# Masked graph attention over partial row sums: ordering of the first row block's loads and of the mean-of-h step between the row-block passes

A Trainium2 kernel in raw Bass, reviewed for correctness before it was run.

## The reference

~~~python
import numpy as np
import jax
import jax.numpy as jnp
def _softmax(x, axis=-1):
    return jax.nn.softmax(x, axis=axis)
def _gelu(x):
    return jax.nn.gelu(x, approximate=True)
def _silu(x):
    return jax.nn.silu(x)
def _sigmoid(x):
    return jax.nn.sigmoid(x)
def _layernorm(x, axis=-1, eps=1e-5):
    m = jnp.mean(x, axis=axis, keepdims=True)
    v = jnp.var(x, axis=axis, keepdims=True)
    return (x - m) / jnp.sqrt(v + eps)
def _scatter_add(tgt, idx, src, axis=0):
    return tgt.at[idx].add(src)
def _segment_sum(src, seg, n):
    return jax.ops.segment_sum(src, seg, n)
kernel_name = 'mk_adj_preln_d1_adj_256_915fe2'
def setup_inputs(seed: int = 0):
    np.random.seed(seed)
    _w = jnp.asarray
    def _rec_inputs():
        import jax
        import jax.numpy as jnp
        _gk = jax.random.key(seed)
        x = -0.0005207 + 1.001 * jax.random.normal(jax.random.fold_in(_gk, 1), (8192, 256), jnp.float32)
        _w = (1.0 + jnp.arange(8192, dtype=jnp.float32)) ** -0.5
        _w = _w / _w.mean()
        _pij = jnp.clip(0.00195312 * _w[:, None] * _w[None, :], 0.0, 1.0)
        _a = jax.random.uniform(jax.random.fold_in(_gk, 2), (8192, 8192)) < _pij
        adj = _a.astype(jnp.int32)
        return x, adj
    x, adj = _rec_inputs()
    def _L0_gnn_setup():
        import jax, jax.numpy as jnp
        import numpy as np
        N, D = (8192, 256)
        NEG_BIG = -9000000000000000.0
        key = jax.random.key(seed)
        k1, k2, k3 = jax.random.split(key, 3)
        h = jax.random.normal(k1, (N, D), dtype=jnp.float32)
        adj = jax.random.randint(k2, (N, N), 0, 2, dtype=jnp.int32)
        bound = np.sqrt(6.0 / (2 * D + 1)).astype(np.float32)
        a = jax.random.uniform(k3, (2 * D, 1), dtype=jnp.float32, minval=-bound, maxval=bound)
        return {'h': h, 'adj': adj, 'a': a}
    _L0_gnn_all = _L0_gnn_setup()
    _L0_gnn_in = {k: v for k, v in _L0_gnn_all.items() if k in ('a', )}
    del _L0_gnn_all
    return {
        "x": x,
        "adj": adj,
        "L0_gnn_a": _L0_gnn_in["a"],
    }
def reference(x, adj, L0_gnn_a):
    import jax
    import jax.numpy as jnp
    def _L0_gnn_ref(h, adj, a):
        import jax, jax.numpy as jnp
        import numpy as np
        N, D = (8192, 256)
        NEG_BIG = -9000000000000000.0
        d = h.shape[1]
        h1 = h @ a[:d]
        h2 = h @ a[d:]
        e = jax.nn.leaky_relu(h1 + h2.T, negative_slope=0.01)
        attention = jnp.where(adj > 0, e, NEG_BIG)
        attention = jax.nn.softmax(attention, axis=1)
        return attention @ h
    h = jnp.maximum(_layernorm(x, axis=-1), 0.0)
    x = x + _L0_gnn_ref(h, adj, L0_gnn_a)
    return x
_drawn_inputs = setup_inputs
def setup_inputs(seed=0):
    import zlib
    import numpy as np
    out = dict(_drawn_inputs(seed))
    spreads = {}
    factors = {}
    for name, (base, spread) in spreads.items():
        noise = np.random.default_rng([zlib.crc32(name.encode()), seed]).standard_normal(out[name].shape)
        drawn = base * np.exp(spread * noise) if base else spread * noise
        out[name] = jnp.asarray(drawn.astype(out[name].dtype))
    for name, factor in factors.items():
        out[name] = (out[name] * factor).astype(out[name].dtype)
    return out
~~~

## The kernel before

This version deadlocked:

~~~text
DeadlockException: Deadlock detected!
simulate(): machine quiescent with 40 timeline(s) still parked — deadlock:
  core 0 I-1455: parked on SemWait { wait: SyncWait { sync_type: semaphore, id: 139, ant_name: Some("rstd_ready"), wait_mode: sem_ge_imm, wait_value: Some(4), wait_reg: None }, receive_overhead_ns: 4 }
  core 0 I-3442: parked on SemWait { wait: SyncWait { sync_type: semaphore, id: 105, ant_name: Some("x_odd_loaded"), wait_mode: sem_ge_imm, wait_value: Some(32), wait_reg: None }, receive_overhead_ns: 11 }
  core 0 I-5548: parked on DeviceAcquire { device: Engine { engine: PE, component: WAIT_STAGE }, role: OTHER, parts: DeviceParts { mask: 65535, mode: 0 } }
  core 0 I-5548: parked on SemWait { wait: SyncWait { sync_type: semaphore, id: 124, ant_name: Some("lo_ready"), wait_mode: sem_ge_imm, wait_value: Some(3), wait_reg: None }, receive_overhead_ns: 29 }
  core 0 I-5549: parked on DeviceAcquire { device: Engine { engine: PE, component: WAIT_STAGE }, role: OTHER, parts: DeviceParts { mask: 65535, mode: 0 } }
  core 0 I-5550: parked on DeviceAcquire { device: Engine { engine: PE, component: WAIT_STAGE }, role: OTHER, parts: DeviceParts { mask: 65535, mode: 0 } }
  core 0 I-5551: parked on DeviceAcquire { device: Engine { engine: PE, component: WAIT_STAGE }, role: OTHER, parts: DeviceParts { mask: 65535, mode: 0 } }
  core 0 I-5552: parked on DeviceAcquire { device: Engine { engine: PE, component: WAIT_STAGE }, role: OTHER, parts: DeviceParts { mask: 65535, mode: 0 } }
[cut]
~~~

~~~python
import concourse.bass as bass
from concourse import mybir
from contextlib import ExitStack
from collections import namedtuple
Visit = namedtuple("Visit", "v n0 b c0 full prev pb f pa make made nxt head tail")
def masked_graph_attention(nc, x, adj, a, out):
    f32, f32r, i32, i8 = mybir.dt.float32, mybir.dt.float32r, mybir.dt.int32, mybir.dt.int8
    f8 = mybir.dt.float8e5
    ALU = mybir.AluOpType
    ACT = mybir.ActivationFunctionType
    ds = bass.ds
    P = 128
    N, D = x.shape
    G = 4
    BLK = P * G
    NB = N // BLK
    NT = N // P
    CI, PI = 2, 4
    NTOT = NB * NB // CI
    PAIR = 2 * BLK
    WC = D + 2
    HL, LL = 4, 2
    TAIL = 6
    EPS = 1e-5
    SLOPE = 0.01
    HEADROOM = 35.0
    Q = NB // 4
    SH = NB // 2
    NPART = 3 * SH
    NFIN = 2 * SH
    WIDE = NB // CI
    x_w = x.rearrange("(c p e) d -> c p e d", p=P, e=G)
    x_t = x.rearrange("(b t p) d -> b p t d", p=P, t=G)
    out_t = out.rearrange("(b t p) d -> b p t d", p=P, t=G)
    adj_v = adj.rearrange("(b t p) j -> b p t j", p=P, t=G)
    a_row = a.rearrange("k o -> o k")
    part = nc.dram_tensor("part_sums", (SH, P, G, WC), f32, kind="Internal").ap()
    r_dram = nc.dram_tensor("r_rows", (NB, BLK), f32, kind="Internal").ap()
    r_cols = r_dram.rearrange("c (p e) -> c p e", e=G)
    ctx = ExitStack()
    with ctx:
        def sb(name, shape, dt):
            return ctx.enter_context(nc.sbuf_tensor(name, shape, dt))
        def pb(name, shape, dt):
            return ctx.enter_context(nc.psum_tensor(name, shape, dt))
        def sem(name):
            return ctx.enter_context(nc.semaphore(name))
        h_hi = sb("h_hi", [P, NT, WC], f32r)
        h_lo = sb("h_lo", [P, NT, D], f32r)
        adj_in = sb("adj_in", [P, CI, G, BLK], i32)
        mask8 = sb("mask8", [P, CI, G, BLK], f8)
        x_last = adj_in[:, 0, 0:2, :].rearrange("p u j -> p (u j)").bitcast(f32).rearrange("p (e d) -> p e d", e=G)
        mask_words = mask8[:, :, :, :].rearrange("p c t j -> p (c t j)").bitcast(f32).rearrange(
            "p (c t w) -> p c t w", c=CI, t=G)
        W = sb("W", [P, 2, PAIR], f32)
        w_hi = sb("w_hi", [P, HL, PAIR], f32r)
        w_lo = sb("w_lo", [P, LL, PAIR], f32r)
        r_rep = sb("r_rep", [P, 2, BLK], f32)
        ident = sb("ident", [P, P], f32)
        ones = sb("ones", [P, P], f32)
        xb = sb("xb", [P, G, D], f32)
        xo = sb("xo", [P, G, WC], f32)
        hq = sb("hq", [P, G, D], f32)
        hb = sb("hb", [P, G, D], f32)
        stage = sb("stage", [P, G, WC], f32)
        hsum = sb("hsum", [P, D], f32)
        hmean, hshare = hb[:, 0, :], hb[:, 1, :]
        x_bufs = [xb[:, :, :], xo[:, :, 0:D]]
        h_bufs = [hb[:, :, :], stage[:, :, 0:D]]
        prior = xo[:, :, :]
        r_all = sb("r_all", [P, NT], f32)
        g_all = sb("g_all", [P, NT], f32)
        q4 = sb("q4", [P, CI, G], f32)
        bst = sb("bst", [P, CI, G, 6], f32)
        mv = sb("mv", [P, CI, G, 2], f32)
        rstd = sb("rstd", [P, CI, G], f32)
        nmean = sb("nmean", [P, G], f32)
        shift = sb("shift", [P, CI, G], f32)
        zeros = sb("zeros", [P, G], f32)
        mhalf = sb("mhalf", [P, G], f32)
        h12 = sb("h12", [P, CI, 2, G], f32)
        anorm = sb("anorm", [P, 2], f32)
        nshift = sb("nshift", [P, 2], f32)
        nn = sb("nn", [P, 1], f32)
        dsum = sb("dsum", [P, G], f32)
        eps = sb("eps", [P, G], f32)
        half = sb("half", [P, 2], f32)
        zrow = sb("zrow", [P, G], f32)
        den = sb("den", [P, G], f32)
        rinv = sb("rinv", [P, G], f32)
        acc = pb("acc", [P, G, 512], f32)
        T = pb("T", [P, CI, BLK], f32)
        T8 = T[:, :, :].rearrange("p c w -> p (c w)").bitcast(i8).rearrange("p (c i e) -> p c e i", c=CI, e=G)
        a_ps = pb("a_ps", [P, 2 * D], f32)
        hs_ps = pb("hs_ps", [P, 512], f32)
        hs_acc = hs_ps[:, 0:D]
        r_first = acc[:, G - 1, :]
        s_a = sem("a_loaded")
        s_aps = sem("a_in_psum")
        s_adj = [sem(f"adj_loaded{i}") for i in range(CI)]
        s_x = [sem("x_even_loaded"), sem("x_odd_loaded")]
        s_xres = sem("x_rows_of_block_loaded")
        s_xlast = sem("x_of_last_block_loaded")
        s_tail = sem("last_block_step")
        s_rd = sem("r_stored")
        s_rr = sem("r_rep_loaded")
        s_r0 = sem("r_rep_first_ready")
        s_lay = sem("r_first_laid_out")
        s_const = sem("constants_ready")
        s_pool = sem("pool_step")
        s_mask = sem("mask_ready")
        s_gate = sem("convert_gate")
        s_pgate = sem("scale_gate")
        s_lgate = sem("load_gate")
        s_hq = sem("h_scaled")
        s_vgate = sem("aggregate_gate")
        s_T = sem("mask_transposed")
        s_w = sem("w_ready")
        s_hi = sem("hi_ready")
        s_lo = sem("lo_ready")
        s_used = sem("pair_used")
        s_acc = sem("acc_done")
        s_free = sem("acc_evacuated")
        s_part = sem("part_stored")
        s_prior = sem("prior_part_loaded")
        s_add = sem("prior_part_added")
        s_den = sem("den_step")
        s_rinv = sem("rinv_ready")
        s_fin = sem("finish_step")
        s_y = sem("rows_normalised")
        s_o = sem("out_ready")
        s_out = sem("out_stored")
        s_bn = sem("bn_done")
        s_st = sem("stats_ready")
        s_rs = sem("rstd_ready")
        s_z = sem("normed_tiles")
        s_dot = sem("row_sums_done")
        s_ex = sem("exps_ready")
        s_hsum = sem("h_summed_by_tensor")
        s_hs = sem("h_summed_by_pool")
        s_hm = sem("h_total_ready")
        s_hh = sem("h_hi_ready")
        s_hl = sem("h_lo_ready")
        s_ns = sem("nshift_ready")
        s_mean = sem("h_mean_ready")
        block = ctx.enter_context(nc.Block())
        def run(eng, steps, between):
            def visit(V):
                if V.full:
                    steps(V, V.n0, 0, True, False)
                    with eng.Fori(1, WIDE - 1) as it:
                        steps(V, V.n0 + it, it * CI, False, False)
                    steps(V, V.n0 + WIDE - 1, NB - CI, False, True)
                else:
                    steps(V, V.n0, V.c0, True, False)
                    steps(V, V.n0 + 1, V.c0 + CI, False, True)
            def quarter(v, q, prev, make=False, made=False, nxt=None, head=False, turn=False):
                visit(Visit(v=v, n0=2 * v, b=v - SH * q, c0=Q * q, full=False, prev=prev,
                            pb=SH - 1 if turn else v - 1 - SH * q, f=None,
                            pa=v - SH - 1, make=v + 3 if make else None,
                            made=v + 2 if made else None, nxt=v + 1 - SH * q if nxt is None else nxt,
                            head=head, tail=False))
            def finals(m, prev):
                n0 = 2 * NPART + (2 + WIDE) * m
                visit(Visit(v=NPART + 2 * m, n0=n0, b=m, c0=NB - Q, full=False, prev=prev, pb=m + SH - 1, f=2 * m - 1,
                            pa=2 * SH - 1, make=None, made=None, nxt=m + SH,
                            head=False, tail=False))
                tail = isinstance(m, int) and m == SH - 1
                visit(Visit(v=NPART + 2 * m + 1, n0=n0 + 2, b=m + SH, c0=0, full=True, prev="rest", pb=m, f=2 * m,
                            pa=2 * SH + m, make=None, made=None, nxt=None if tail else m + 1,
                            head=False, tail=tail))
            quarter(0, 0, None, head=True)
            quarter(1, 0, "first", make=True)
            with eng.Fori(2, SH - 1) as v:
                quarter(v, 0, "first", make=True, made=True)
            quarter(SH - 1, 0, "first", make=True, made=True, nxt=0)
            quarter(SH, 1, "first", make=True, made=True, turn=True)
            with eng.Fori(SH + 1, NB - 3) as v:
                quarter(v, 1, "added", make=True, made=True)
            quarter(NB - 3, 1, "added", made=True)
            between()
            quarter(NB - 2, 1, "added")
            quarter(NB - 1, 1, "added", nxt=0)
            quarter(2 * SH, 2, "added", turn=True)
            with eng.Fori(2 * SH + 1, NPART - 1) as v:
                quarter(v, 2, "added")
            quarter(NPART - 1, 2, "added", nxt=0)
            finals(0, "added")
            with eng.Fori(1, SH - 1) as m:
                finals(m, "full")
            finals(SH - 1, "full")
        @block.sync
        def _(sp):
            def load_x(c, parity, wait):
                if wait:
                    sp.wait_ge(s_z, G * (c - 1))
                sp.dma_start(x_bufs[parity], x_w[c]).then_inc(s_x[parity], 16)
            def load_more_x(c):
                sp.wait_ge(s_z, G * c)
                sp.sem_inc(s_lgate, 1)
                sp.dma_start(x_bufs[0], x_w[c]).then_inc(s_x[0], 16)
            def load_adj(b, c, n, kc, wait):
                if wait:
                    sp.wait_ge(s_mask, n * CI + kc - 1)
                    sp.sem_inc(s_lgate, 1)
                sp.dma_start(adj_in[:, kc, :, :], adj_v[b, :, :, ds(c * BLK, BLK)]).then_inc(s_adj[kc], 16)
            def load_r(V):
                if V.head:
                    sp.wait_ge(s_aps, 1)
                    sp.wait_ge(s_dot, 2 * G * Q + 2)
                    sp.wait_ge(s_rd, 16 * 2)
                else:
                    sp.wait_ge(s_rd, 16 * (V.nxt + 1))
                    sp.sem_inc(s_lgate, 1)
                    sp.wait_ge(s_w, PI * V.n0)
                    sp.sem_inc(s_lgate, 1)
                    sp.wait_ge(s_rr, 16 * V.v)
                sp.sem_inc(s_lgate, 1)
                sp.dma_start(r_rep[:, (V.v + 1) % 2, :], r_dram[ds(V.nxt, 1), :].partition_broadcast(P)).then_inc(
                    s_rr, 16)
            def steps(V, n, c, first, last):
                if V.head and first:
                    load_x(0, 0, False)
                    sp.dma_start(r_rep[:, 1, :], a_row.partition_broadcast(P)).then_inc(s_a, 16)
                    load_x(1, 1, False)
                for kc in range(CI):
                    if V.head and not first:
                        load_x(c + kc, kc, True)
                    load_adj(V.b, c + kc, n, kc, not (V.head and first))
                    if V.make is not None and first and kc == 0:
                        load_more_x(V.make)
                    if V.nxt is not None and last and kc == 0:
                        load_r(V)
            run(sp, steps, lambda: None)
            sp.wait_ge(s_mask, NTOT * CI - 1)
            sp.dma_start(x_last, x_t[NB - 1]).then_inc(s_xlast, 16)
            for t in range(G):
                sp.wait_ge(s_tail, TAIL * (t + 1))
                sp.dma_start(out_t[NB - 1][:, t, :], x_last[:, t, :]).then_inc(s_out, 16)
            sp.wait_ge(s_out, 16 * (NFIN - 1 + G))
        @block.gpsimd
        def _(pool):
            nc.gpsimd.memset(ident[:], 0.0).then_inc(s_pool, 1)
            nc.gpsimd.memset(ones[:], 1.0)
            nc.gpsimd.memset(mhalf[:], -0.5)
            nc.gpsimd.memset(half[:], 0.5)
            nc.gpsimd.memset(eps[:], EPS)
            nc.gpsimd.memset(zeros[:], 0.0)
            nc.gpsimd.memset(hsum[:], 0.0).then_inc(s_hs, 1)
            pool.wait_ge(s_pool, 1)
            nc.gpsimd.affine_select(out=ident[:], in_=ident[:], compare_op=ALU.not_equal, fill=1.0, base=0,
                                    pattern=[[-1, P]], channel_multiplier=1).then_inc(s_const, 1)
            pool.wait_ge(s_const, 1)
            pool.wait_ge(s_dot, 2)
            nc.gpsimd.tensor_tensor(nshift[:], anorm[:], half[:], ALU.pow).then_inc(s_pool, 1)
            pool.wait_ge(s_pool, 2)
            nc.gpsimd.tensor_scalar(anorm[:], nshift[:], -float(D) ** 0.5, HEADROOM,
                                    ALU.mult, ALU.add).then_inc(s_pool, 1)
            pool.wait_ge(s_pool, 3)
            nc.gpsimd.tensor_scalar(nn[:], anorm[:, 0:1], anorm[:, 1:2], 0.0, ALU.min, ALU.min).then_inc(s_ns, 1)
            def norm(c, parity):
                pool.wait_ge(s_st, c + 1)
                if not isinstance(c, int) or c > 1:
                    pool.wait_ge(s_z, G * (c - 1) if isinstance(c, int) and c < Q else G * c)
                nc.gpsimd.tensor_tensor(rstd[:, parity, :], mv[:, parity, :, 1], eps[:], ALU.add).then_inc(s_pool, 1)
                if not isinstance(c, int) or c > 0:
                    pool.wait_ge(s_rs, c)
                nc.gpsimd.tensor_tensor(nmean[:], zeros[:], mv[:, parity, :, 0], ALU.subtract)
                pool.wait_ge(s_pool, 2 * c + 4)
                nc.gpsimd.tensor_tensor(rstd[:, parity, :], rstd[:, parity, :], mhalf[:], ALU.pow).then_inc(s_pool, 1)
                pool.wait_ge(s_pool, 2 * c + 5)
                nc.gpsimd.tensor_tensor(shift[:, parity, :], nmean[:], rstd[:, parity, :], ALU.mult).then_inc(s_rs, 1)
            def scale_h(c, parity):
                h = h_bufs[parity]
                pool.wait_ge(s_z, G * (c + 1))
                pool.wait_ge(s_ex, c + 1)
                if not isinstance(c, int) or c > 0:
                    pool.wait_ge(s_hl, c)
                pool.sem_inc(s_pgate, 1)
                for e in range(G):
                    last = nc.gpsimd.tensor_scalar(hq[:, e, :], h[:, e, :], q4[:, parity, e:e + 1], 1.0,
                                                   ALU.mult, ALU.mult)
                last.then_inc(s_hq, 1)
            def sum_rows(c):
                for e in range(G):
                    pool.wait_ge(s_hs, G * (c - Q) + e + 1)
                    nc.gpsimd.tensor_tensor(hsum[:], hsum[:], hb[:, e, :], ALU.add).then_inc(s_hs, 1)
            def rest_h(c, parity):
                pool.wait_ge(s_hh, c + 1)
                pool.wait_ge(s_hq, c + 1)
                tiles = ds(G * c, G)
                nc.gpsimd.tensor_tensor(h_lo[:, tiles, 0:D], hq[:, :, :], h_hi[:, tiles, 0:D].bitcast(f32),
                                        ALU.subtract)
                nc.gpsimd.tensor_tensor(h_hi[:, tiles, D + 1:WC],
                                        q4[:, parity, :].rearrange("p (e o) -> p e o", o=1),
                                        h_hi[:, tiles, D:D + 1].bitcast(f32), ALU.subtract).then_inc(s_hl, 1)
            def add_prior(V):
                pool.wait_ge(s_prior, 16 * (V.pa + 1))
                pool.wait_ge(s_free, G * V.v)
                nc.gpsimd.tensor_tensor(stage[:, :, :], stage[:, :, :], prior, ALU.add).then_inc(s_add, 1)
            def finish(f, t):
                i = G * f + t
                if t == 0:
                    pool.wait_ge(s_xres, 16 * (f + 1))
                pool.wait_ge(s_y, i + 1)
                nc.gpsimd.tensor_tensor(xb[:, t, :], xb[:, t, :], stage[:, t, 0:D], ALU.add).then_inc(s_fin, 1)
                pool.wait_ge(s_fin, i + 1)
                nc.gpsimd.tensor_tensor(xb[:, t, :], xb[:, t, :], hshare, ALU.add).then_inc(s_o, 1)
            def steps(V, n, c, first, last):
                if V.head and first:
                    norm(0, 0)
                    norm(1, 1)
                    scale_h(0, 0)
                    rest_h(0, 0)
                if V.head:
                    for kc in range(CI):
                        if c + kc + 2 < Q:
                            norm(c + kc + 2, kc)
                        if c + kc + 1 < Q:
                            scale_h(c + kc + 1, (kc + 1) % CI)
                            rest_h(c + kc + 1, (kc + 1) % CI)
                if V.made is not None and first:
                    scale_h(V.made, 0)
                    sum_rows(V.made)
                if V.prev in ("added", "rest") and first:
                    add_prior(V)
                if V.make is not None and first:
                    norm(V.make, 0)
                if V.made is not None and first:
                    rest_h(V.made, 0)
                if V.prev in ("full", "rest") and last:
                    for t in range(G):
                        finish(V.f, t)
            run(pool, steps, lambda: None)
        @block.scalar
        def _(act):
            def h_rows(c, parity, tiles):
                h = h_bufs[parity]
                xs = x_bufs[parity]
                if 0 in tiles:
                    act.wait_ge(s_rs, c + 1)
                    if isinstance(c, int) and c < Q:
                        if c > 1:
                            act.wait_ge(s_hl, c - 1)
                            act.wait_ge(s_hsum, c - 1)
                    else:
                        act.wait_ge(s_hl, c)
                        if isinstance(c, int) and c == Q:
                            act.wait_ge(s_hsum, Q)
                for e in tiles:
                    nc.scalar.activation(h[:, e, :], xs[:, e, :], ACT.Relu, bias=shift[:, parity, e:e + 1],
                                         scale=rstd[:, parity, e:e + 1]).then_inc(s_z, 1)
            def exps(c, parity):
                k = ds(G * c, G)
                act.wait_ge(s_dot, 2 * G * (c + 1) + 2)
                if isinstance(c, int) and c < Q:
                    if c == 0:
                        act.wait_ge(s_ns, 1)
                    if c > 1:
                        act.wait_ge(s_hl, c - 1)
                else:
                    act.wait_ge(s_hl, c)
                nc.scalar.activation(r_all[:, k], h12[:, parity, 0, :], ACT.Exp, bias=nn[:], scale=1.0 - SLOPE)
                nc.scalar.activation(g_all[:, k], h12[:, parity, 1, :], ACT.Exp, bias=nn[:], scale=SLOPE - 1.0)
                nc.scalar.activation(q4[:, parity, :], h12[:, parity, 1, :], ACT.Exp, bias=nn[:]).then_inc(s_ex, 1)
            def store_r(c):
                act.wait_ge(s_ex, c + 1)
                if not isinstance(c, int) or c > 0:
                    act.wait_ge(s_rd, 16 * c)
                act.dma_start(r_cols[c], r_all[:, ds(G * c, G)]).then_inc(s_rd, 16)
            def round_h(c, parity, tiles):
                h = h_bufs[parity]
                if 0 in tiles:
                    act.wait_ge(s_z, G * (c + 1))
                    act.wait_ge(s_ex, c + 1)
                for e in tiles:
                    nc.scalar.activation(h_hi[:, ds(G * c + e, 1), 0:D], h[:, e:e + 1, :], ACT.Copy,
                                         scale=q4[:, parity, e:e + 1])
                if G - 1 in tiles:
                    nc.scalar.activation(h_hi[:, ds(G * c, G), D:D + 1],
                                         q4[:, parity, :].rearrange("p (e o) -> p e o", o=1), ACT.Copy).then_inc(s_hh, 1)
            def convert(n, kc, wait):
                act.wait_ge(s_adj[kc], 16 * (n + 1))
                if wait:
                    act.wait_ge(s_T, n * CI + kc - 1)
                act.sem_inc(s_gate, 1)
                nc.scalar.activation(mask8[:, kc, :, :].rearrange("p t j -> p (t j)"),
                                     adj_in[:, kc, :, :].rearrange("p t j -> p (t j)"),
                                     ACT.Sign, bias=mhalf[:, 0:1], scale=1.0, saturate=False).then_inc(s_mask, 1)
            def round_w(g, k, wait):
                act.wait_ge(s_w, g + 1)
                if wait:
                    act.wait_ge(s_used, g + 1 - HL)
                nc.scalar.activation(w_hi[:, k % HL, :], W[:, k % 2, :], ACT.Relu).then_inc(s_hi, 1)
            def evacuate(V):
                if V.prev in ("first", "added"):
                    if isinstance(V.v, int) and V.v == 1:
                        act.wait_ge(s_hl, Q)
                        act.wait_ge(s_hsum, Q)
                    else:
                        act.wait_ge(s_part, 16 * (V.v - 1))
                elif isinstance(V.f, int) and V.f == 0:
                    act.wait_ge(s_part, 16 * NPART)
                else:
                    act.wait_ge(s_o, G * V.f)
                for t in range(G):
                    if t < G - 1:
                        act.wait_ge(s_acc, (G - 1) * (V.v - 1) + t + 1)
                    else:
                        act.wait_ge(s_used, PI * V.n0)
                    nc.scalar.activation(stage[:, t, :], acc[:, t, 0:WC], ACT.Copy).then_inc(s_free, 1)
            def store_part(V):
                if V.prev == "first":
                    act.wait_ge(s_free, G * V.v)
                    act.dma_start(part[V.pb], stage[:, :, :]).then_inc(s_part, 16)
                else:
                    act.wait_ge(s_add, V.pa + 1)
                    act.dma_start(part[V.pb], stage[:, :, :]).then_inc(s_part, 16)
            def load_prior(V):
                if isinstance(V.pa, int) and V.pa == 0:
                    act.wait_ge(s_z, G * Q)
                else:
                    act.wait_ge(s_add, V.pa)
                act.wait_ge(s_part, 16 * (V.pa + 1))
                act.dma_start(prior, part[V.pb]).then_inc(s_prior, 16)
            def load_x_again(V):
                if isinstance(V.f, int) and V.f == 0:
                    act.wait_ge(s_z, G * NB)
                else:
                    act.wait_ge(s_out, 16 * V.f)
                act.dma_start(xb[:, :, :], x_t[V.pb]).then_inc(s_xres, 16)
            def normalise(f, t):
                i = G * f + t
                if t == 0:
                    act.wait_ge(s_rinv, f + 1)
                if not isinstance(f, int) or i > 0:
                    act.wait_ge(s_o, i)
                nc.scalar.activation(stage[:, t, 0:D], stage[:, t, 0:D], ACT.Copy, scale=rinv[:, t:t + 1])
                nc.scalar.activation(hshare, hmean, ACT.Copy, scale=zrow[:, t:t + 1]).then_inc(s_y, 1)
            def store_out(V):
                act.wait_ge(s_o, G * (V.f + 1))
                act.dma_start(out_t[V.pb], xb[:, :, :]).then_inc(s_out, 16)
            def start_step(V, c, k):
                kc = k // 2
                if k % 2 == 0 and c + 2 < Q:
                    h_rows(c + 2, kc, range(G))
                if k % 2 == 1 and c + 1 < Q:
                    exps(c + 1, (kc + 1) % CI)
                    round_h(c + 1, (kc + 1) % CI, range(G))
                    store_r(c + 1)
            def side_work(V, k):
                if V.made is not None:
                    if k == 0:
                        round_h(V.made, 0, [0, 1])
                    if k == 2:
                        round_h(V.made, 0, [2, 3])
                        store_r(V.made)
                if V.prev is not None:
                    if k == 1:
                        evacuate(V)
                if V.make is not None:
                    if k == 3:
                        h_rows(V.make, 0, [0, 1])
                    if k == 4:
                        h_rows(V.make, 0, [2, 3])
                    if k == 7:
                        exps(V.make, 0)
                if V.prev in ("first", "added") and k == 4:
                    store_part(V)
                if V.prev in ("added", "rest") and k == 0:
                    load_prior(V)
                if V.prev in ("full", "rest"):
                    if k == 2:
                        load_x_again(V)
                    if k == 4:
                        normalise(V.f, 0)
                    if k == 5:
                        normalise(V.f, 1)
                    if k == 6:
                        normalise(V.f, 2)
                        normalise(V.f, 3)
                    if k == 7:
                        store_out(V)
            def steps(V, n, c, first, last):
                if V.head and first:
                    act.wait_ge(s_a, 16)
                    nc.scalar.activation(a_ps[:, :], r_rep[:, 1, :], ACT.Copy).then_inc(s_aps, 1)
                    act.wait_ge(s_const, 1)
                    convert(0, 0, False)
                    h_rows(0, 0, range(G))
                    h_rows(1, 1, range(G))
                    exps(0, 0)
                    act.wait_ge(s_lay, 1)
                    nc.scalar.activation(r_rep[:, 0, :], r_first, ACT.Copy).then_inc(s_r0, 1)
                    round_h(0, 0, range(G))
                    store_r(0)
                for k in range(PI):
                    kc = k // 2
                    if k % 2 == 0 and not (V.tail and last and kc == 1):
                        convert(n + (kc + 1) // CI, (kc + 1) % CI, not (V.head and first and kc == 0))
                    round_w(n * PI + k, k, not (V.head and first))
                    if V.head:
                        start_step(V, c + kc, k)
                    if first:
                        side_work(V, k)
                    if last:
                        side_work(V, PI + k)
            def mean():
                act.wait_ge(s_hm, 1)
                act.wait_ge(s_hl, NB)
                nc.scalar.activation(hmean, hs_acc, ACT.Copy, scale=1.0 / N).then_inc(s_mean, 1)
            run(act, steps, mean)
        @block.vector
        def _(dve):
            def stats(c, parity, loaded, tiles):
                xs = x_bufs[parity]
                if 0 in tiles:
                    dve.wait_ge(s_x[parity], 16 * loaded)
                    if not isinstance(c, int) or c > 1:
                        dve.wait_ge(s_rs, c - 1 if isinstance(c, int) and c < Q else c)
                for e in tiles:
                    last = nc.vector.bn_stats(bst[:, parity, e, :], xs[:, e, :])
                if G - 1 in tiles:
                    last.then_inc(s_bn, 1)
                    dve.wait_ge(s_bn, c + 1)
                    dve.sem_inc(s_vgate, 1)
                    for e in range(G):
                        last = nc.vector.bn_aggr(mv[:, parity, e, :], bst[:, parity, e, :])
                    last.then_inc(s_st, 1)
            def scores(c, parity, tiles):
                h = h_bufs[parity]
                early = isinstance(c, int) and c < Q
                out = [r_rep[:, 1, 0:D], r_rep[:, 1, D:2 * D]] if early else [xo[:, 0, 0:D], xo[:, 1, 0:D]]
                if 0 in tiles:
                    if early:
                        if c > 1:
                            dve.wait_ge(s_ex, c - 1)
                    else:
                        dve.wait_ge(s_ex, c)
                for e in tiles:
                    dve.wait_ge(s_z, G * c + e + 1)
                    for j in range(2):
                        dve.wait_ge(s_dot, 2 * G * c + 2 * e + j + 1)
                        nc.vector.scalar_tensor_tensor(out[j], h[:, e, :], 1.0, a_ps[:, j * D:(j + 1) * D],
                                                       ALU.mult, ALU.mult, accum_out=h12[:, parity, j, e:e + 1]
                                                       ).then_inc(s_dot, 1)
            def weights(V, c, c_tot, g, k, wait):
                dve.wait_ge(s_T, c_tot + 1)
                if wait:
                    dve.wait_ge(s_lo, g - 1)
                for u in range(2):
                    e = 2 * (k % 2) + u
                    last = nc.vector.scalar_tensor_tensor(W[:, k % 2, u * BLK:(u + 1) * BLK], r_rep[:, V.v % 2, :],
                                                          g_all[:, ds(G * c + e, 1)], T8[:, k // 2, e, :],
                                                          ALU.max, ALU.mult)
                last.then_inc(s_w, 1)
            def subtract(g, k, wait):
                dve.wait_ge(s_hi, g + 1)
                if wait:
                    dve.wait_ge(s_used, g + 1 - LL)
                nc.vector.scalar_tensor_tensor(w_lo[:, k % LL, :], W[:, k % 2, :], 0.0, w_hi[:, k % HL, :].bitcast(f32),
                                               ALU.max, ALU.subtract).then_inc(s_lo, 1)
            def denominators(V):
                if V.prev == "rest":
                    dve.wait_ge(s_add, V.pa + 1)
                else:
                    dve.wait_ge(s_free, G * V.v)
                f = V.f
                if not isinstance(f, int) or f > 0:
                    dve.wait_ge(s_y, G * f)
                nc.vector.tensor_tensor(dsum[:], stage[:, :, D], stage[:, :, D + 1], ALU.add).then_inc(s_den, 1)
                dve.wait_ge(s_den, 3 * f + 1)
                nc.vector.tensor_scalar(zrow[:], dsum[:], 0.0, None, ALU.is_equal).then_inc(s_den, 1)
                dve.wait_ge(s_den, 3 * f + 2)
                nc.vector.tensor_tensor(den[:], zrow[:], dsum[:], ALU.add).then_inc(s_den, 1)
                dve.wait_ge(s_den, 3 * f + 3)
                nc.vector.reciprocal(rinv[:], den[:]).then_inc(s_rinv, 1)
            dve.wait_ge(s_a, 16)
            for j in range(2):
                nc.vector.scalar_tensor_tensor(stage[:, j, 0:D], r_rep[:, 1, j * D:(j + 1) * D], 1.0,
                                               r_rep[:, 1, j * D:(j + 1) * D], ALU.mult, ALU.mult,
                                               accum_out=anorm[:, j:j + 1]).then_inc(s_dot, 1)
            stats(0, 0, 1, range(G))
            stats(1, 1, 1, range(G))
            dve.wait_ge(s_aps, 1)
            scores(0, 0, range(G))
            dve.wait_ge(s_r0, 1)
            def side_work(V, k):
                if V.make is not None:
                    if k == 1:
                        stats(V.make, 0, V.make - 1, [0, 1])
                    if k == 2:
                        stats(V.make, 0, V.make - 1, [2, 3])
                    if k >= 4:
                        scores(V.make, 0, [k - 4])
                if V.prev in ("full", "rest") and k == 4:
                    denominators(V)
            def steps(V, n, c, first, last):
                if first and not V.head:
                    dve.wait_ge(s_rr, 16 * V.v)
                for k in range(PI):
                    kc = k // 2
                    g = n * PI + k
                    if V.head:
                        m = c + kc
                        dve.wait_ge(s_ex, m + 1)
                        weights(V, m, n * CI + kc, g, k, not (first and k < 2))
                        if k % 2 == 0 and m + 2 < Q:
                            stats(m + 2, kc, m // 2 + 2, range(G))
                        if m + 1 < Q:
                            scores(m + 1, (kc + 1) % CI, [0, 1] if k % 2 == 0 else [2, 3])
                        subtract(g, k, not (first and k < LL))
                    else:
                        if not (isinstance(V.v, int) and V.v == 1 and first and k < 2):
                            subtract(g - 2, (k + 2) % 4, True)
                        weights(V, c + kc, n * CI + kc, g, k, True)
                    if first:
                        side_work(V, k)
                    if last:
                        side_work(V, PI + k)
            run(dve, steps, lambda: None)
            for k in range(2, 4):
                subtract(NTOT * PI - 4 + k, k, True)
            dve.wait_ge(s_xlast, 16)
            dve.wait_ge(s_mean, 1)
            dve.wait_ge(s_y, G * (NFIN - 1))
            for t in range(G):
                if t < G - 1:
                    dve.wait_ge(s_acc, (G - 1) * (NPART + NFIN - 1) + t + 1)
                else:
                    dve.wait_ge(s_used, NTOT * PI)
                col = slice(t, t + 1)
                nc.vector.tensor_scalar(dsum[:, col], acc[:, t, D:D + 1], acc[:, t, D + 1:WC], None,
                                        ALU.add).then_inc(s_tail, 1)
                dve.wait_ge(s_tail, TAIL * t + 1)
                nc.vector.tensor_scalar(zrow[:, col], dsum[:, col], 0.0, None, ALU.is_equal).then_inc(s_tail, 1)
                dve.wait_ge(s_tail, TAIL * t + 2)
                nc.vector.tensor_tensor(den[:, col], zrow[:, col], dsum[:, col], ALU.add).then_inc(s_tail, 1)
                nc.vector.scalar_tensor_tensor(x_last[:, t, :], hmean, zrow[:, col], x_last[:, t, :],
                                               ALU.mult, ALU.add).then_inc(s_tail, 1)
                dve.wait_ge(s_tail, TAIL * t + 4)
                nc.vector.reciprocal(rinv[:, col], den[:, col]).then_inc(s_tail, 1)
                dve.wait_ge(s_tail, TAIL * t + 5)
                nc.vector.scalar_tensor_tensor(x_last[:, t, :], acc[:, t, 0:D], rinv[:, col], x_last[:, t, :],
                                               ALU.mult, ALU.add).then_inc(s_tail, 1)
        @block.tensor
        def _(pe):
            pe.wait_ge(s_const, 1)
            def transpose_mask(n, kc, wait):
                g = n * CI + kc
                pe.wait_ge(s_mask, g + 1)
                if wait:
                    pe.wait_ge(s_w, 2 * (g - 1))
                for t in range(G):
                    last = nc.tensor.transpose(T[:, kc, t * P:(t + 1) * P], mask_words[:, kc, t, :], ident[:])
                last.then_inc(s_T, 1)
            def lay_out_first_r():
                pe.wait_ge(s_ex, 1)
                cells = r_first.rearrange("p (q e) -> p e q", e=G)
                for e in range(G):
                    last = nc.tensor.transpose(cells[:, e, :], r_all[:, e:e + 1].to_broadcast([P, P]), ident[:])
                last.then_inc(s_lay, 1)
            def sum_h(c, parity):
                h = h_bufs[parity]
                pe.wait_ge(s_z, G * (c + 1))
                for e in range(G):
                    last = nc.tensor.matmul(hs_acc, ones[:], h[:, e, :], start=c == 0 and e == 0,
                                            stop=False, skip_group_check=True)
                last.then_inc(s_hsum, 1)
            def add_row_sums():
                pe.wait_ge(s_hs, G * (NB - Q) + 1)
                nc.tensor.matmul(hs_acc, ones[:], hsum[:], start=False, stop=True,
                                 skip_group_check=True).then_inc(s_hm, 1)
            def products(V, c, g, k, start, stop):
                pe.wait_ge(s_hi, g + 1)
                pe.wait_ge(s_lo, g + 1)
                for t in range(G):
                    if start and not V.head:
                        pe.wait_ge(s_free, G * (V.v - 1) + t + 1)
                    for u in range(2):
                        tile = G * c + 2 * (k % 2) + u
                        cols = slice(u * BLK + t * P, u * BLK + (t + 1) * P)
                        rhs_hi = h_hi[:, ds(tile, 1), :].rearrange("p o w -> p (o w)")
                        rhs_lo = h_lo[:, ds(tile, 1), :].rearrange("p o w -> p (o w)")
                        nc.tensor.matmul(acc[:, t, 0:WC], w_hi[:, k % HL, cols], rhs_hi,
                                         start=start and u == 0, stop=False)
                        nc.tensor.matmul(acc[:, t, 0:D], w_hi[:, k % HL, cols], rhs_lo, start=False, stop=False)
                        last = nc.tensor.matmul(acc[:, t, 0:WC], w_lo[:, k % LL, cols], rhs_hi,
                                                start=False, stop=stop and u == 1)
                    if stop and t < G - 1:
                        last.then_inc(s_acc, 1)
                last.then_inc(s_used, 1)
            def steps(V, n, c, first, last):
                if V.head and first:
                    transpose_mask(0, 0, False)
                    lay_out_first_r()
                    sum_h(0, 0)
                    transpose_mask(0, 1, False)
                    sum_h(1, 1)
                if first and not V.head and not V.full:
                    pe.wait_ge(s_hl, V.c0 + Q)
                for k in range(PI):
                    kc = k // 2
                    if V.head:
                        pe.wait_ge(s_hl, c + kc + 1)
                    products(V, c + kc, n * PI + k, k, first and k == 0, last and k == PI - 1)
                    if k % 2 == 0 and not (V.tail and last):
                        transpose_mask(n + 1, kc, True)
                    if V.head and k % 2 == 1 and c + kc + 2 < Q:
                        sum_h(c + kc + 2, kc)
            run(pe, steps, add_row_sums)
_INS = ['x', 'adj', 'L0_gnn_a']
def kernel(**inputs):
    import numpy as _np
    import concourse.bacc as _bacc
    from concourse import mybir as _mybir
    from concourse.bass_utils import run_bass_kernel_spmd as _run
    nc = _bacc.Bacc("TRN2", target_bir_lowering=False, num_devices=1)
    arrays, args = {}, []
    for name in _INS:
        v = _np.ascontiguousarray(inputs[name])
        arrays[f"in_{name}_dram"] = v
        args.append(nc.dram_tensor(f"in_{name}_dram", v.shape, _mybir.dt.from_np(v.dtype), kind="ExternalInput").ap())
    shape = inputs["x"].shape
    args.append(nc.dram_tensor("out_dram", shape, _mybir.dt.from_np(_np.dtype("float32")), kind="ExternalOutput").ap())
    masked_graph_attention(nc, *args)
    r = _run(nc, [arrays], core_ids=[0])
    return r.results[0]["out_dram"]
~~~

## The change

The kernel computes pre-layernorm masked graph attention over 16 column blocks. It accumulates rows 0–4095 in four column quarters through a DRAM partial buffer and rows 4096–8191 in one pass, and it normalises x while the first quarter is already running. This change lets the opening visit issue all four x loads and mask loads before it waits to refill the scratch half of `r_rep`. It also splits the single hook between visits in two: TensorE adds the row sums once h is complete, and ScalarE reads the mean two visits later, when TensorE can already have passed its part.

~~~diff
--- before.py
+++ after.py
@@ -143,9 +143,9 @@
         s_hl = sem("h_lo_ready")
         s_ns = sem("nshift_ready")
         s_mean = sem("h_mean_ready")
         block = ctx.enter_context(nc.Block())
-        def run(eng, steps, between):
+        def run(eng, steps, h_made=None, h_summed=None):
             def visit(V):
                 if V.full:
                     steps(V, V.n0, 0, True, False)
                     with eng.Fori(1, WIDE - 1) as it:
@@ -177,11 +177,14 @@
             quarter(SH, 1, "first", make=True, made=True, turn=True)
             with eng.Fori(SH + 1, NB - 3) as v:
                 quarter(v, 1, "added", make=True, made=True)
             quarter(NB - 3, 1, "added", made=True)
-            between()
+            if h_made is not None:
+                h_made()
             quarter(NB - 2, 1, "added")
             quarter(NB - 1, 1, "added", nxt=0)
+            if h_summed is not None:
+                h_summed()
             quarter(2 * SH, 2, "added", turn=True)
             with eng.Fori(2 * SH + 1, NPART - 1) as v:
                 quarter(v, 2, "added")
             quarter(NPART - 1, 2, "added", nxt=0)
@@ -228,11 +231,11 @@
                         load_x(c + kc, kc, True)
                     load_adj(V.b, c + kc, n, kc, not (V.head and first))
                     if V.make is not None and first and kc == 0:
                         load_more_x(V.make)
-                    if V.nxt is not None and last and kc == 0:
+                    if V.nxt is not None and last and kc == (1 if V.head else 0):
                         load_r(V)
-            run(sp, steps, lambda: None)
+            run(sp, steps)
             sp.wait_ge(s_mask, NTOT * CI - 1)
             sp.dma_start(x_last, x_t[NB - 1]).then_inc(s_xlast, 16)
             for t in range(G):
                 sp.wait_ge(s_tail, TAIL * (t + 1))
@@ -330,9 +333,9 @@
                     rest_h(V.made, 0)
                 if V.prev in ("full", "rest") and last:
                     for t in range(G):
                         finish(V.f, t)
-            run(pool, steps, lambda: None)
+            run(pool, steps)
         @block.scalar
         def _(act):
             def h_rows(c, parity, tiles):
                 h = h_bufs[parity]
@@ -508,9 +511,9 @@
             def mean():
                 act.wait_ge(s_hm, 1)
                 act.wait_ge(s_hl, NB)
                 nc.scalar.activation(hmean, hs_acc, ACT.Copy, scale=1.0 / N).then_inc(s_mean, 1)
-            run(act, steps, mean)
+            run(act, steps, h_summed=mean)
         @block.vector
         def _(dve):
             def stats(c, parity, loaded, tiles):
                 xs = x_bufs[parity]
@@ -617,9 +620,9 @@
                     if first:
                         side_work(V, k)
                     if last:
                         side_work(V, PI + k)
-            run(dve, steps, lambda: None)
+            run(dve, steps)
             for k in range(2, 4):
                 subtract(NTOT * PI - 4 + k, k, True)
             dve.wait_ge(s_xlast, 16)
             dve.wait_ge(s_mean, 1)
@@ -707,9 +710,9 @@
                     if k % 2 == 0 and not (V.tail and last):
                         transpose_mask(n + 1, kc, True)
                     if V.head and k % 2 == 1 and c + kc + 2 < Q:
                         sum_h(c + kc + 2, kc)
-            run(pe, steps, add_row_sums)
+            run(pe, steps, h_made=add_row_sums)
 _INS = ['x', 'adj', 'L0_gnn_a']
 def kernel(**inputs):
     import numpy as _np
     import concourse.bacc as _bacc
~~~

## The check

The check is the build for the chip, then a run in the instruction-level simulator with its race detector on. The run must end, and the outputs must be finite and agree with the reference within bounds. The ways it can end:

A. it passes
B. a data race: two accesses to the same memory (SBUF, PSUM or DRAM) that nothing orders, a PSUM bank conflict among them
C. a semaphore race: a wait that different increments can meet, or an increment or clear that is not ordered with a wait and can change what the wait sees
D. deadlock or hang: instructions wait on each other for ever, whether the build finds the cycle, the simulator stops, or the run times out
E. NaN or inf turns up in an output or on the way
F. wrong values: finite, but they differ from the reference by more than the check allows
G. a read of memory that was never written or still holds another tile's data, or an access out of bounds
H. the build refuses the kernel: no space, an operand or instruction that the hardware rules do not allow, or a check of the builder such as low-precision accumulation
I. the chip stops the program with an error

## The review, before the run

**Opening visit, SP.** In step 1 SP now issues `load_x(2)`, `load_adj(.,2)`, `load_x(3)` and `load_adj(.,3)` before `load_r`. Their waits are s_z 4, s_mask 1, s_z 8 and s_mask 2, all met early. DVE's `stats(3, 1, 2)` therefore gets x_odd 32, `norm(3)` gets s_st 4, and ScalarE's `h_rows(3)` gets s_rs 4.

`load_r` waits for s_dot 34 = 2 + 8·4. DVE reaches that in step 1, k=1, after `scores(3,[2,3])`. Those need s_z 16 (ScalarE step 0, k=2), s_hi 5 and s_used 3, all from earlier work. The next thing SP owes is adj_even 48 for `convert(2,0)`, which ScalarE reaches at step 1, k=2. No cycle.

**Opening visit, other engines.**
- PE's `transpose_mask(1,0)` needs mask 3 (ScalarE k=2) and s_w 2.
- `transpose_mask(1,1)` needs mask 4, `(2,0)` needs 5, and `(2,1)` needs 6 from visit 1, k=0. ScalarE issues that one before it blocks in `evacuate`.
- Pool runs `norm(3)` before `scale_h(2)`, so ScalarE and Pool do not wait on each other.

**Mean step.** s_hs ends at 1 + 4·12 = 49, which is what `add_row_sums` waits for after visit 13. To leave visit 13, PE needs mask 58, from `convert(28,1)` in visit 14. ScalarE now waits on s_hm only after visit 15, and its visit 15 `evacuate` already implies PE has passed that matmul. `hmean` is `hb[:, 0, :]`; its last readers (`scale_h(15)`, `sum_rows(15)`, `round_h(15)`, `scores(15)`) are ordered by s_hm, s_hl 16 and the s_dot wait in `exps(15)`.

**Doubtful place: `xo`.** It is x buffer 1, the late `scores` scratch, and `prior`. In visits 9–12 `load_prior` fills it at k=0 and `scores(make)` overwrites rows 0 and 1 from k=4. Pool runs `add_prior(V)` before `norm(V.make)`. So the chain add, s_rs, `h_rows`, s_z, `scores` holds.

In the other direction, `exps(make)` waits for every s_dot of the visit before ScalarE issues the next `load_prior`. The `pa == 0` branch is never taken, because visit 9 is inside `Fori`. The same ScalarE order covers it.

**Partial sums.** There are 24 stores, in visits 1–24. `evacuate` waits 16·(v−1), and the f=0 case waits 16·24. Prior load pa reads the store numbered pa+1: pa=8 needs 144, pa=16 needs 272, pa=23 needs 384. `stage` is stored only after s_free or s_add.

**r_rep.** The refill waits s_w ≥ 4·n0 and s_rr ≥ 16·v. After the opening visit, `store_r` for row `nxt` is always from an earlier visit. The first refill also waits for s_aps and all 34 dots.

**Steady pipeline.**
- `W` is reused after `subtract(g-2)`.
- `w_lo` waits for products g−2 and `w_hi` for products g−4.
- T waits s_w ≥ 2(g−1), and mask8 waits for its transpose.
- Delayed subtracts: visit 1 skips two and the end issues 510 and 511.
- Steps: 48 + 8·10 = 128.

**PSUM.** acc uses four banks, T two, `a_ps` one and `hs_ps` one. `r_first` in acc bank 3 is read (s_r0) before products(0) through s_lo. Each later start waits for its own s_free. `hs_ps` is started once, then accumulates.

**Finals and tail.** f runs 0..14, so s_y reaches 60, and s_out reaches 16·(15+4) as waited. `load_x_again` waits for the previous store. s_tail is six per tile. `x_last` reuses adj_in slot 0 after mask 255.

**Values.** Sign in fp8e5 gives bytes 60 or −68, and Relu drops the negative ones. Column order 4p+e agrees in `x_w`, T8 and `r_cols`. Rows without neighbours have zero sums, so `zrow` supplies the mean. The hi/lo split omits only lo·lo. No operand shape changes.

Least trust: the `xo` reuse, which rests on Pool and ScalarE program order rather than a direct wait.

Chances: A 0.75, B 0.07, C 0.03, D 0.07, E 0.01, F 0.04, G 0.01, H 0.01, I 0.01.

Forecast: A

## The result

The version passed the check.

## Why

The earlier run and the code show what the change had to undo. On SP, the old opening visit ran `load_r` in step 1 at `kc == 0`, before `load_x(3)`. On DVE, `stats(3, 1, 2)` comes in step 0 at k=2, before the remaining `scores`.

- SP at `load_r` needed `sp.wait_ge(s_dot, 2 * G * Q + 2)`, which is 34. DVE had passed the two `anorm` dots and the scores of h tiles 0 and 1, so the count stood at 2 + 8 + 8 = 18.
- DVE at `stats` needed `x_odd_loaded` at 32. The second increment belongs to `load_x(3)`, which stood behind `load_r`.

The report shows the DVE wait (32). It also shows two dependants: ScalarE's `h_rows(3)` on `rstd_ready` 4 and PE's third product on `lo_ready` 3. SP's own wait is in the cut part and follows from the code.

The new condition `kc == (1 if V.head else 0)` puts `load_x(3)` and its mask load first. Their waits are s_z 8 and s_mask 2. DVE then reaches 34 in step 1, k=1, with `scores(3)`. The next mask load SP owes, `adj_loaded0` 48, is first needed by `convert(2, 0)` in step 1, k=2. The wait was moved and not dropped, so `r_rep` half 1 is still refilled only after `s_aps` and all 34 dots. Dropping the wait for the dots would leave the refill unordered with `scores(2)` and `scores(3)`, which write their products into that half; the readers of `a_row` would still be ordered through `s_rd` 32.

The old hook held a second cycle. On PE, `add_row_sums` came after visit 13. The last step there, n=27, holds `transpose_mask(28, 1)`, which waits for mask 58. On ScalarE, `mean` came before visit 14, whose first instruction, at step 28, k=0, is `convert(28, 1)`. So s_mask stood at 57. ScalarE would have waited for `s_hm` from PE while PE waited for mask 58 from ScalarE. No run shows this cycle: the earlier run stopped at the first one. Now `mean` stands after visit 15 and PE's hook stays after visit 13. By count, after visit 14 would also do (not run).

The count behind `add_row_sums` holds. `sum_rows` runs for tiles 4 to 15 in visits 2 to 13, so s_hs ends at 1 + 4·12 = 49, the value waited for.

`mean` overwrites `hb[:, 0, :]`. The last `h_rows` into it is in visit 12. `act.wait_ge(s_hl, NB)` follows `rest_h(15)` and so `round_h(15)`. `s_hm` follows `sum_rows(15)`, and `exps(15)` has waited for the dots. Leaving `mean` two visits later is harmless, since the first `normalise` belongs to visit 25.

The buffer `xo` rests on program order: Pool runs `add_prior(V)` before `norm(V.make, 0)`.

The passed run covers races, counts and values together. It does not say how much slack either moved wait has, or whether the kernel became faster.

## On a chip

No run on a chip is shown. The Trainium skill ("ScalarE: Activation LUTs") says that `exp` is a table of cubics measured off by up to 165 ULP. Whether the `float32r` products and the `ACT.Sign` write into `float8e5` behave on a chip as simulated rests on nothing shown.

## The review in hindsight

The forecast was right. The step that decided it was placing the moved SP wait against what each engine still needed: "DVE reaches that in step 1, k=1, after `scores(3,[2,3])`", together with the check that the next mask load SP owes is not needed until ScalarE's step 1, k=2. The second was "PE needs mask 58, from `convert(28,1)` in visit 14", which shows why `mean` could not stay where it was.

One real gap is on the mean. The review lists the last readers of `hb[:, 0, :]` before `mean` writes it, but not the first readers after. Those are `normalise` from visit 25 on, behind `act.wait_ge(s_rinv, f + 1)`, and the vector tail behind `dve.wait_ge(s_mean, 1)`. That side holds, but the review left it open.

## What to carry to other kernels

When one engine both issues loads and waits to reuse a buffer, list what stands behind that wait in its program order, and check that nothing on the way to the awaited count needs it. The first run stopped on such a wait: 34 dots in front of a load that the last dots needed.

A hook placed at the same point in every engine's stream is not the same point in time. Where one engine prepares the next step's data a visit ahead, count the highest value the other engine needs before it can reach its hook. A simulator stops at the first cycle, so look for the next one by count before calling a deadlock repaired.
